# A change to a kernel

A Trainium2 kernel in raw Bass for eight cores. Each change is traced through the code before it is run; then its result is given, and at the end why.

## The inputs

From the reference program:

~~~python
kernel_name = 'mk_decoder_postln_d2_seqx_r8_97d042'
~~~

The reference program's inputs, by name, type and shape, before any split over the cores:

~~~text
x: float32 [32, 100, 256]
ctx_512: float32 [32, 1444, 64]
L0_attn_Wq: float32 [256, 256]
L0_attn_bq: float32 [256]
L0_attn_Wk: float32 [256, 256]
L0_attn_bk: float32 [256]
L0_attn_Wv: float32 [256, 256]
L0_attn_bv: float32 [256]
L0_attn_Wo: float32 [256, 256]
L0_attn_bo: float32 [256]
L0_xattn_Wq: float32 [256, 256]
L0_xattn_Wkv_expand: float32 [512, 64]
L0_xattn_Wout: float32 [256, 256]
L0_ffn_W1: float32 [1024, 256]
L0_ffn_W2: float32 [256, 1024]
L1_attn_w_norm: float32 [256]
L1_attn_w_qkv: float32 [384, 256]
L1_attn_w_out: float32 [256, 256]
L1_xattn_Wq: float32 [2048, 256]
L1_xattn_w_kc_q: float32 [16, 128, 192]
L1_xattn_w_kc_kv: float32 [16, 128, 64]
L1_xattn_W_qr: float32 [16, 192, 64]
L1_xattn_W_kr: float32 [16, 64, 64]
L1_xattn_Wo: float32 [256, 2048]
L1_ffn_w_gate: float32 [1024, 256]
L1_ffn_w_up: float32 [1024, 256]
L1_ffn_w_down: float32 [256, 1024]
~~~

## The kernel

This version passes the check below. Parts that the changes do not touch are left out, as marked.

~~~python
from contextlib import ExitStack
import numpy as np
import concourse.bass as bass
from concourse import mybir
F32 = mybir.dt.float32
F16 = mybir.dt.float16
BF16 = mybir.dt.bfloat16
ALU = mybir.AluOpType
ACT = mybir.ActivationFunctionType
AX = mybir.AxisListType
P = 128
CORES = 8
BY_BATCH = ("x", "ctx_512")
SLOTS = 4
HALF = SLOTS // 2
D = 256
DC = D // P
FF = 1024
FC = FF // P
LAT = 64
H0, HD0 = 16, 16
H1, KV1, HD1 = 32, 8, 8
HX, KX, QX, RX = 16, 128, 192, 64
QH = QX // 2
NKEY = 1444
NCH = 12
# ... lines 27 to 34 left out
HPB = 4
VROWS = P // HPB
SUM_ROW = HD0
NPIECE = 3
WSCALE = 64.0
UH = 4
UNITS = HX // UH
PAIRS = NCH // 2
CPIECE = NCH // NPIECE
# ... lines 44 to 56 left out
    return next(g for g, group in enumerate(GROUPS) if stage in group)
# ... lines 58 to 64 left out
        for stage in GROUPS[g]:
# ... lines 66 to 77 left out
def shape_constants(T):
# ... lines 79 to 92 left out
    cos1 = np.tile(np.concatenate([c, c], 1), (1, H1 + KV1)).astype(np.float32)
    sin1 = np.tile(np.concatenate([-s, s], 1), (1, H1 + KV1)).astype(np.float32)
# ... lines 95 to 102 left out
def decoder_kernel(nc, a):
    B, T, _ = a["x"].shape
    assert B == SLOTS and T <= P and HPB * T <= 512
    UQ = UH * T
    HU = UQ // 2
    with ExitStack() as ctx:
        def sb(name, shape, dt=F32):
            return ctx.enter_context(nc.sbuf_tensor(name, shape, dt))
        sems = {}
        def sem(name):
            if name not in sems:
                sems[name] = ctx.enter_context(nc.semaphore(name))
            return sems[name]
        ident = sb("ident_sb", [P, P])
        ident_b = sb("ident_b", [P, P], BF16)
        ident_h = sb("ident_h", [P, P], F16)
        ident_m = sb("ident_m", [P, P], F16)
        ones = sb("ones", [P, P])
        mhalf = sb("mhalf", [P, 1])
# ... lines 122 to 127 stand in the diff
        rows1 = sb("rows1_sb", [P, P // PART1])
        picks0 = sb("picks0_sb", [P, HPB, HD0 + 1])
        picks1 = sb("picks1_sb", [P, HPB, HD1 + 1])
        cos1 = sb("cos1_sb", [T, (H1 + KV1) * HD1])
        sin1 = sb("sin1_sb", [T, (H1 + KV1) * HD1])
# ... lines 133 to 135 left out
        w_a0 = {k: w_a0_all[:, n] for n, k in enumerate(("Wq", "Wk", "Wv", "Wo"))}
# ... lines 137 to 141 left out
        w_f0a = sb("f0_W1", [P, DC, FF])
        w_f0b = sb("f0_W2", [P, FC, D])
        w_norm = sb("w_norm_sb", [T, D])
        NQKV = (H1 + 2 * KV1) * HD1
        w_qkv_i = sb("w_qkv_i", [P, DC, NQKV], BF16)
        w_out_i = sb("w_out_i", [P, DC, D], BF16)
        w_f1g, w_f1d = w_f0a, w_f0b
        w_f1u = w_a0_all[:].rearrange("p n c e -> p (n c e)").rearrange("p (c f) -> p c f", c=DC)
# ... lines 150 to 169 left out
        score_room = sb("scores", [P, SLOTS, HPB * T])
        scores = [score_room[0:T, j].rearrange("t (h k) -> t h k", h=HPB) for j in range(SLOTS)]
# ... lines 172 to 187 left out
        w_f1s = [[parts_room[:, (2 * n + low) * DC:(2 * n + low + 1) * DC, :] for low in range(2)] for n in range(2)]
# ... lines 189 to 199 left out
        keyT_hi = [b.bitcast(F16)[:, 0:NKEY] for b in hid_room]
        q_hl = [sb(f"q_hl{i}", [P, UQ], F16) for i in range(2)]
        q_hm = [sb(f"q_hm{i}", [LAT + 1, UQ], F16) for i in range(2)]
        q_odd = [sb(f"q_odd{i}", [P, HU], F16) for i in range(2)]
        pmax = sb("pmax", [T, UH, NPIECE])
# ... lines 205 to 219 left out
        def part(rows, *shape):
# ... lines 221 to 223 left out
            views = [r[0:rows, at:at + n] for r in room]
# ... lines 225 to 228 left out
        wq_h, kckv_h, woT_h = [[w[:, lo:hi] for w in w128_h]
                               for lo, hi in ((0, D), (D, D + LAT), (D + LAT, D + LAT + D))]
# ... lines 231 to 243 left out
        def group_keys(j):
            return rot[j][:, H1 * HD1:].rearrange("t (g d) -> t g d", g=KV1).unsqueeze(2)\
                .broadcast_to([T, KV1, H1 // KV1, HD1])
# ... lines 247 to 250 left out
                    (w_out, a["L1_attn_w_out"].rearrange("(c p) e -> p c e", p=P))]
        x0_loads = [(w_x0kv, a["L0_xattn_Wkv_expand"]),
                    (w_x0q, a["L0_xattn_Wq"].rearrange("(c p) e -> p c e", p=P)),
                    (w_x0o, a["L0_xattn_Wout"].rearrange("(c p) e -> p c e", p=P))]
        f0_loads = [(w_f0a, a["L0_ffn_W1"].rearrange("(c p) e -> p c e", p=P)),
# ... lines 256 to 264 stand in the diff
        ROUND_AT = "hid_b"
        PREP_FROM = "ln3"
        PREP_TO = "out_a1"
        PREP_SLOTS = (1, 3)
        prep_points = [(stage, j) for stage, j in front_order() if j in PREP_SLOTS
# ... lines 270 to 275 stand in the diff
            eng.wait_ge(sem(name), j * R + r + 1)
        step_count = {"vector_step": 0, "pool_step": 0}
        def after_step(eng, name):
            step_count[name] += 1
            eng.wait_ge(sem(name), step_count[name])
        def need_round(eng, name, j, r, R):
            eng.wait_ge(half_sem(name, j), r * HALF + j % HALF + 1)
        FILL = {"x0_pause": 1, "oT1": 1, "ln3": 1, "normed": 2, "quant_x": 3, "quant_xT": 1, "qkv1": 1, "rope": 2, "low1": 3,
                "qT1": 1, "kT1": 1, "kT1_pause": 4, ("a1", 0, "scores"): 2, ("a1", 0, "turn"): 2, ("a1", 1, "scores"): 2,
                "quant_o": 3, "out_a1": 2}
        FILL_TURN, FILL_QUERY, FILL_MAX, FILL_ROW, FILL_CHUNK = 4, 4, 2, 4, 4
        EARLY_KEYS = {(("a1", 2 * n, "values"), SLOTS - 1): n for n in range(NPIECE)}
# ... lines 288 to 292 left out
        def need_nth(eng, name, j, tag, tags):
            if tags is XNORMS:
                eng.wait_ge(sem(name), norm_order.index((tag, j, 0)) + 1)
            else:
                eng.wait_ge(half_sem(name, j), tags.index(tag) * HALF + j % HALF + 1)
        def norm_sem(name, j):
            return sem(name) if name.startswith("xnorm") else half_sem(name, j)
        NU = SLOTS * UNITS
        NPAIR = NU * PAIRS
        SUM_OPS = PAIRS
        def added(g):
            U, p = divmod(g, PAIRS)
# ... lines 305 to 311 stand in the diff
        FFN = [("gate", 0), ("up", 0), ("gate", 1), ("up", 1)]
        def between(U, p):
# ... lines 314 to 320 stand in the diff
                uses.append([(FFN[p - 2][0], j - 1, FFN[p - 2][1])])
            if u == 2 and 0 < j < SLOTS - 1 and p == 1:
                uses.append([("down", j - 1, 0)])
            if u == UNITS - 2 and p in KEYS_AT and j < SLOTS - 1:
                uses.append([("keys", j + 1, KEYS_AT.index(p))])
            if p == 0 and u == UNITS - 2 and j + 1 < SLOTS:
                uses.append([("turn", j + 1, 0)])
            return uses
        def unit_items(g):
            U, p = divmod(g, PAIRS)
# ... lines 331 to 364 stand in the diff
            ends = [("front_end", j, 0) for j in range(SLOTS)]
            return ends[:1] + [("turn", 0, 0)] + late + [("query", 0, 0)] + ends[1:] \
                + maxima_of(0, 0, MAXIMA) + [("row", 0, 0), ("query", 1, 0)] \
                + [("chunk", 0, 0), ("chunk", 1, 0)]
        def tail():
# ... lines 370 to 374 left out
        ITEMS = opening() + [x for g in range(NPAIR) for x in unit_items(g)] + tail()
        norm_order = [item for item in ITEMS if item[0] in XNORMS]
        USES = ("keys", "query", "max", "row", "sums", "out", "flip", "gate", "up", "down", "turn")
        numbers = {x: n for n, x in enumerate(x for x in ITEMS if x[0] in USES and x[:2] != ("turn", 0))}
        BY_ACT = ("row",)
        act_count = {x: n + 1 for n, x in enumerate(x for x in numbers if x[0] in BY_ACT)}
        dve_count = {x: n + 1 for n, x in enumerate(x for x in numbers if x[0] not in BY_ACT)}
        def released(eng, item):
            if item in act_count:
                eng.wait_ge(sem("act_read"), act_count[item])
            else:
                eng.wait_ge(sem("dve_read"), dve_count[item])
        switch = ITEMS.index(("front_end", SLOTS - 1, 0))
        before, last_in, bank_of, first_use = {}, {}, {}, {}
        held = None
        FIRST_QUERY = ("query", 0, 0)
        before[FIRST_QUERY], first_use[FIRST_QUERY], bank_of[FIRST_QUERY] = [], [], SCORE[:1]
        for at, item in enumerate(ITEMS):
            if item == FIRST_QUERY:
                continue
            if item in numbers and item not in bank_of or item[0] == "out_begin":
# ... lines 396 to 409 left out
        def _(sp):
            sp.dma_start(xf_room[:], a["x"].rearrange("b t d -> t b d")).then_inc(sem("x_in"), 16)
            sp.dma_start(ctx_head[:], a["ctx_512"][:, 0:T, :].rearrange("b t d -> t b d")).then_inc(sem("x_in"), 16)
            sp.dma_start(ident[:], a["ident"]).then_inc(sem("x_in"), 16)
            def load(pairs, name):
                for dst, src in pairs:
                    sp.dma_start(dst[:], src).then_inc(sem(name), 16)
# ... lines 417 to 420 left out
            def load_head(h):
                i = h % 2
                if h >= 2:
                    sp.wait_ge(sem("head_weights_used"), h - 1)
                for dst, src in ((w128_h[i], a["head_w128"][h]), (w96_h[i], a["head_w96"][h]), (w64_h[i], a["head_w64"][h])):
                    sp.dma_start(dst, src).then_inc(sem(f"head_weights{i}"), 16)
# ... lines 427 to 430 left out
            sp.wait_ge(sem("tables_set"), 1)
            full = (KP - 1) * NCH
            for j in range(SLOTS):
                sp.dma_start(ctx_tok[j][0:KP - 1, :, :], a["ctx_512"][j, 0:full, :].rearrange("(p c) d -> p c d", c=NCH))\
                    .then_inc(sem("ctx_in"), 16)
                sp.dma_start(ctx_tok[j][KP - 1:KP, 0:LASTK, :], a["ctx_512"][j, full:NKEY, :]
# ... lines 437 to 444 stand in the diff
                for k in range(NPIECE):
                    sp.wait_ge(sem("key_again"), j * NPIECE + k + 1)
                    lo, hi = chunk_at(k * CPIECE), chunk_at((k + 1) * CPIECE)
                    sp.dma_start(keyT_hi[j][LAT:P, lo:hi], keyT_hi[j][0:LAT, lo:hi]).then_inc(sem("key_twice"), 16)
            sp.wait_ge(sem("key_ones"), 1)
            for j in range(1, SLOTS):
                need_round(sp, "a1_scores", j, H1 // HPB - 1, H1 // HPB)
                sp.dma_start(keyT_lo[j][LAT:LAT + 1, :], keyT_lo[0][LAT:LAT + 1, :]).then_inc(sem("ones_again"), 16)
            repeat_keys(1)
            for j in range(SLOTS):
                if j + 2 < SLOTS:
                    repeat_keys(j + 2)
                need(sp, "final", j)
                sp.dma_start(a["out"][j], y[j][:]).then_inc(sem("stored"), 16)
            sp.wait_ge(sem("stored"), 16 * B)
        @block.tensor
        def _(pe):
            def mm(out, lhsT, rhs, start=True, stop=True):
                return nc.tensor.matmul(out, lhsT, rhs, start=start, stop=stop)
# ... lines 464 to 466 left out
            def fill(n):
                for _ in range(2 * n):
                    mm(psum[:, ACC, 0:2 * P], ident_b[:], filler)
# ... lines 470 to 513 left out
            def attention_round(j, stage):
                tag, r, half = stage
                heads, groups, hd, picks = (H0, H0, HD0, picks0) if tag == "x0" else (H1, KV1, HD1, picks1)
# ... lines 517 to 550 left out
            def front(j, stage):
# ... lines 552 to 565 left out
                elif stage == "kv_x0":
# ... lines 567 to 570 left out
                    mm(bank[0:T, DC * T:DC * T + D], ctx_headT[j][:], w_x0kv[:, D:2 * D]).then_inc(sem("kv_x0"), 1)
# ... lines 572 to 594 left out
                elif stage in ("hid_a", "hid_b"):
                    second = stage == "hid_b"
# ... lines 597 to 601 left out
                    feature_major(bank, w_f0a, xT[j], range(second * HPB, (second + 1) * HPB)).then_inc(half_sem("hid0", j), 1)
                elif stage == "out_f0":
                    need(pe, "gelu", j)
                    project(bank[0:T, 0:D], hid[j], w_f0b, FC).then_inc(sem("out_f0"), 1)
# ... lines 606 to 626 left out
            def project_heads(out, j, first, end):
                pe.wait_ge(sem("unit_out"), j * UNITS + end * UNITS // (HX // 2))
# ... lines 629 to 648 left out
            def score_chunk(n):
                U, c = divmod(n, NCH)
                j = U // UNITS
                if c == 0:
# ... lines 653 to 656 left out
                    pe.wait_ge(sem("q_again"), U + 1)
# ... lines 658 to 663 left out
                mm(out, keyT_lo[j][:, at:at + K], q_hm[U % 2][:], False, True).then_inc(sem("chunk_scores"), 1)
            def value_pair(g):
                U, p = divmod(g, PAIRS)
                pe.wait_ge(sem("chunk_exp"), (2 * g + 2))
                if p == 0 and U >= 1:
                    pe.wait_ge(sem("context_copied"), U)
# ... lines 670 to 676 left out
            def walk(items):
                for item in items:
# ... lines 679 to 690 left out
                    elif what == "out_begin":
# ... lines 692 to 706 left out
                    elif what == "query":
                        j, u = divmod(i, UNITS)
                        if u < 2 and j == 0:
                            need(pe, "xT4_sb", j)
                        elif u < 2:
                            released(pe, ("turn", j, 0))
                        for pair in range(UH // 2):
                            h = u * UH + 2 * pair
                            last = split_product(out[:, pair * T:(pair + 1) * T],
                                                 [[score_w[:, low, c, h:h + 2, :].rearrange("p h l -> p (h l)")
                                                   for c in range(DC)] for low in range(2)], xTx[j])
                        last.then_inc(sem("work_ready"), 1)
                        if i == 0:
                            fill(FILL_QUERY)
# ... lines 721 to 734 stand in the diff
                    elif what == "row":
                        pe.wait_ge(sem("umax"), (i + 1))
                        for h in range(UH):
                            last = mm(out[LAT:LAT + 1, h * T:(h + 1) * T], umax[:, h:h + 1], ident_m[0:T, 0:T])
                        last.then_inc(sem("work_ready"), 1)
                    elif what == "sums":
# ... lines 741 to 743 left out
                        else:
                            pe.wait_ge(sem("prob_sum"), i * SUM_OPS + PAIRS - 2)
                            pe.wait_ge(sem("chunk_exp"), 2 * NPAIR)
                            parts = [psums[:, 0], psums[:, 1], prob[(NPAIR - 1) % 4][:, 0], prob[(NPAIR - 1) % 4][:, 1]]
                        for n, part_of in enumerate(parts):
                            K = KP if n < 2 else chunk_keys(NCH - 1)
                            for half in range(2):
                                last = mm(out[half * LAT:(half + 1) * LAT, 0:HU], ones[0:K, 0:LAT],
                                          part_of[0:K, half * HU:(half + 1) * HU], n == 0, n == len(parts) - 1)
# ... lines 753 to 758 left out
                    elif what in ("gate", "up"):
                        released(pe, ("flip", i, 0))
                        pe.wait_ge(sem("w_split"), SPLITS)
                        for n in range(HPB):
                            m = k * HPB + n
                            last = split_product(out[:, n * T:(n + 1) * T],
                                                 [[w[:, c, m * P:(m + 1) * P] for c in range(DC)] for w in w_f1s[what == "up"]],
                                                 xTf)
                        last.then_inc(sem("work_ready"), 1)
                    elif what == "down":
                        pe.wait_ge(sem("late_weights"), 16 * len(late_loads))
# ... lines 770 to 775 left out
            for stage, j in front_order():
                if (stage, j) == (ROUND_AT, 0):
                    pe.wait_ge(sem("wabs"), 1)
                    mm(psum[:, 3, 0:2], ones[:], wstat[:, 0:2]).then_inc(sem("wabs_sum"), 1)
# ... lines 780 to 788 left out
        def _(act):
            def run(out, in_, func=ACT.Copy, **kw):
                return nc.scalar.activation(out, in_, func, **kw)
            def measure_weights():
                act.wait_ge(sem("a1_weights"), 16 * len(a1_loads))
                run(wtmp, w_qkv[:], ACT.Abs, accum_out=wstat[:, 0:1]).then_inc(sem("wabs_qkv"), 1)
                act.wait_ge(sem("wabs_qkv"), 1)
                run(wtmp[:, :, 0:D], w_out[:], ACT.Abs, accum_out=wstat[:, 1:2]).then_inc(sem("wabs"), 1)
            def prepare_head(n):
# ... lines 798 to 800 left out
                if third == 0:
                    act.wait_ge(sem("qrkr"), h + 1)
                    run(qrkr[i].rearrange("p c d -> p (c d)"), psum[0:QH, 1, 0:2 * LAT]).then_inc(sem("qrkr_sb"), 1)
                elif third == 1:
                    act.wait_ge(sem("cqk"), h + 1)
                    run(cqk[i], psum[:, 1, 2 * LAT:3 * LAT]).then_inc(sem("cqk_sb"), 1)
# ... lines 807 to 815 left out
            def front(j, stage):
                bank = front_bank[j]
                if isinstance(stage, tuple):
                    tag, r, half = stage
                    R, hd = (H0 // HPB, HD0) if tag == "x0" else (H1 // HPB, HD1)
                    if half == "values":
                        need_round(act, tag + "_values", j, r, R)
                        run(outT[j], bank[:, PVC:PVC + T]).then_inc(half_sem(tag + "_outT", j), 1)
                    elif half != "scores":
                        need_round(act, tag + "_turned", j, r, R + 1)
                        if half == "turn":
                            run(probsT[j][:], bank[0:T, 0:HPB * T].rearrange("p (h t) -> p h t", h=HPB), ACT.Exp,
                                scale=hd ** -0.5).then_inc(half_sem(tag + "_exp", j), 1)
# ... lines 829 to 833 left out
                elif stage in ("xT0", "xT1", "oT1", "xT2"):
# ... lines 835 to 837 left out
                    run(xT[j][:], two(bank)).then_inc(sem(stage + "_sb"), 1)
                elif stage == "qk0":
                    need(act, "qk0", j)
                    for n, bias in enumerate((0, 1)):
                        for c in range(DC):
                            z = bank[:, (n * DC + c) * T:(n * DC + c + 1) * T]
                            run(expq[j][:, n, c, :], z, ACT.Exp, bias=b_a0[:, bias, c:c + 1])
                            last = run(reluq[j][:, n, c, :], z, ACT.Relu, bias=b_a0[:, bias, c:c + 1])
                    last.then_inc(sem("exp_relu"), 1)
                elif stage == "kv_x0":
                    need(act, "kv_x0", j)
                    act.wait_ge(sem("tables_set"), 1)
                    run(kT0[j][:], two(bank)).then_inc(sem("kT0"), 1)
                    run(vaug[j][:, :, 0:HD0], bank[0:T, DC * T:DC * T + D].rearrange("p (h d) -> p h d", h=H0))\
                        .then_inc(sem("x0_v"), 1)
                elif stage == "q_x0":
                    need(act, "q_x0", j)
                    run(qT[j][:], two(bank)).then_inc(sem("x0_qT"), 1)
                elif stage == "hid_b":
                    if j % 2 == 1:
                        for i in (j - 1, j):
                            need(act, "grid", i)
                            run(hid[i][:], hid[i][:], ACT.Gelu_apprx_tanh).then_inc(sem("gelu"), 1)
                elif stage == "normed":
                    need(act, "ln3", j)
                    run(normed[j][:], xf[j][:], ACT.Square, accum_out=stat[j][:, 10:11]).then_inc(sem("squares"), 1)
                elif stage in ("quant_xT", "quant_oT"):
                    need(act, stage, j)
                    run(quantT[j][:], two(bank.bitcast(BF16))).then_inc(sem(stage + "_sb"), 1)
                elif stage == "rope":
                    need(act, "rotated", j)
                    q = rot[j][:, 0:H1 * HD1].rearrange("t (h d) -> t h d", d=HD1)
                    for s in (0, 2):
                        run(qparts[j][:, :, s, :], q)
                    for s in (0, 1):
                        last = run(kparts[j][:, :, s, :].rearrange("t (g r) d -> t g r d", g=KV1), group_keys(j))
                    last.then_inc(sem("high1"), 1)
                elif stage == "qT1":
# ... lines 876 to 881 stand in the diff
                    run(keyT_hi[j][0:LAT, lo:hi], w[0:LAT, 0:hi - lo]).then_inc(sem("key_again"), 1)
                    return
                run(keyT_hi[j][0:LAT, lo:hi], w[0:LAT, 0:hi - lo])
                run(keyT_hi[j][LAT:P, lo:hi], w[0:LAT, 0:hi - lo]).then_inc(sem("key_again"), 1)
            def early_keys(k):
# ... lines 887 to 889 left out
            def exp_chunk(n):
# ... lines 891 to 896 left out
                run(prob[g % 4][0:K, s, :], psum[0:K, SCORE[n % len(SCORE)], 0:UQ], ACT.Exp).then_inc(sem("chunk_exp"), 1)
            def walk(items):
                for item in items:
# ... lines 900 to 904 left out
                    elif what == "context":
                        act.wait_ge(sem("pairs_used"), (i + 1) * PAIRS)
                        u = i % UNITS
                        run(ctxn[u // 2][:, u % 2 * HU:(u % 2 + 1) * HU], psum[:, ACC, 0:HU]).then_inc(sem("context_copied"), 1)
                    elif what in ("ln5_end", "final_end"):
# ... lines 910 to 920 stand in the diff
                    elif what in ("turn", "keys", "query", "flip", "gate", "row"):
                        act.wait_ge(sem("work_ready"), numbers[item] + 1)
                        w = work_bank(item)
                        if what == "turn":
                            run(xTx[i][:, :, 0:T], two(w)).then_inc(sem("x_high"), 1)
                        elif what == "row":
                            run(q_hm[i % 2][LAT:LAT + 1, :], w[LAT:LAT + 1, 0:UQ]).then_inc(sem("act_read"), 1)
                        elif what == "keys":
                            copy_keys(i, k, w)
                        elif what == "query":
                            even, odd = w[0:LAT, 0:HU], w[LAT:P, 0:HU]
                            run(q_hl[i % 2][0:LAT, 0:HU], even, scale=1.0 / WSCALE)
                            run(q_odd[i % 2][LAT:P, :], odd, scale=1.0 / WSCALE)
                            run(q_hl[i % 2][0:LAT, HU:UQ], odd, scale=1.0 / WSCALE).then_inc(sem("q_high"), 1)
                        elif what == "flip":
                            run(xTf[:, :, 0:T], two(w)).then_inc(sem("f_high"), 1)
                        else:
                            run(fhid[:, k, :], w[:, 0:HPB * T], ACT.Tanh, scale=0.5 / WSCALE).then_inc(sem("tanh"), 1)
            for stage, j in front_order():
                if (stage, j) == (ROUND_AT, 0):
                    measure_weights()
                front(j, stage)
                if (stage, j) in PREPARE:
# ... lines 944 to 949 stand in the diff
            V = nc.vector
            dve.wait_ge(sem("x_in"), 48)
            dve.wait_ge(sem("tables"), 16 * len(table_loads))
            V.tensor_copy(ident_b[:], ident[:])
            V.tensor_copy(ident_h[:], ident[:])
            V.tensor_scalar(ident_m[:], ident[:], -1.0, None, ALU.mult)
            V.tensor_copy(mask[:], causal[:].unsqueeze(1).broadcast_to([T, HPB, T])).then_inc(sem("tables_made"), 1)
            def round_weights():
                dve.wait_ge(sem("wabs_sum"), 1)
                V.tensor_scalar(wstat[:, 2:3], psum[:, 3, 0:1], 1.0 / (D * NQKV), EPS, ALU.mult, ALU.max)
                V.tensor_scalar(wstat[:, 3:4], psum[:, 3, 1:2], 1.0 / (D * D), EPS, ALU.mult, ALU.max)\
# ... lines 961 to 963 left out
                V.tensor_scalar(wstat[:, 6:8], wstat[:, 2:4], 1.0 / 127.0, None, ALU.mult).then_inc(sem("wscale"), 1)
                dve.wait_ge(sem("wscale"), 3)
                dve.wait_ge(sem("wabs"), 1)
                for n, (w, wi, width) in enumerate(((w_qkv, w_qkv_i, NQKV), (w_out, w_out_i, D))):
                    t = wtmp[:, :, 0:width]
                    V.tensor_scalar(t, w[:], wstat[:, 4 + n:5 + n], MAGIC, ALU.mult, ALU.add).then_inc(sem("wround"), 1)
                    dve.wait_ge(sem("wround"), 3 * n + 1)
                    V.tensor_scalar(t, t, MAGIC, -1.0, ALU.subtract, ALU.max).then_inc(sem("wround"), 1)
# ... lines 972 to 974 left out
            def variance(j, tag, tags, name, t, st):
                V.bn_stats(st[:, 0:6], t[:]).then_inc(sem("vector_step"), 1)
                after_step(dve, "vector_step")
                V.bn_aggr(st[:, 6:8], st[:, 0:6]).then_inc(norm_sem(name + "_var", j), 1)
            def normalise(j, tag, tags, name, out, t, st):
                need_nth(dve, name + "_rstd", j, tag, tags)
                V.tensor_scalar(out[:], t[:], st[:, 6:7], st[:, 9:10], ALU.subtract, ALU.mult).then_inc(sem(tag), 1)
# ... lines 982 to 986 left out
            def attention_round(j, stage):
                tag, r, half = stage
                heads, hd = (H0, HD0) if tag == "x0" else (H1, HD1)
# ... lines 990 to 992 left out
                if half == "scores":
# ... lines 994 to 996 left out
                    V.tensor_tensor(scores[j][:], raw, rowmax[j][:].unsqueeze(2).broadcast_to([T, HPB, T]),
                                    ALU.subtract).then_inc(half_sem(tag + "_shifted", j), 1)
# ... lines 999 to 1008 left out
            def quantise(pair, src, col, tag):
# ... lines 1010 to 1019 left out
                V.tensor_scalar(both[:, :, 5:6], both[:, :, 4:5], 127.0, None, ALU.mult).then_inc(sem("vector_step"), 1)
# ... lines 1021 to 1025 left out
                for j in pair:
                    V.tensor_scalar(quant[j][:], src[j][:], MAGIC, 127.0, ALU.subtract, ALU.min).then_inc(sem(tag), 1)
            def front(j, stage):
# ... lines 1029 to 1035 left out
                elif stage == "v0":
                    need(dve, "v0", j)
                    need(dve, "phi", j)
                    for c in range(DC):
                        V.scalar_tensor_tensor(out=kv0[j][:, c, :], in0=bank[:, c * T:(c + 1) * T],
                                               scalar=b_a0[:, 2, c:c + 1], in1=reluq[j][:, 1, c, :],
                                               op0=ALU.add, op1=ALU.mult).then_inc(sem("phi_v"), 1)
# ... lines 1043 to 1059 left out
                elif stage in ("hid_a", "hid_b"):
                    half = int(stage == "hid_b")
# ... lines 1062 to 1085 left out
                elif stage == "rope":
                    need(dve, "rot_sin", j)
                    n = (H1 + KV1) * HD1
                    V.tensor_tensor(qkv[j][:, 0:n], qkv[j][:, 0:n], cos1[:], ALU.mult).then_inc(sem("vector_step"), 1)
# ... lines 1090 to 1098 left out
                elif stage == "kT1":
                    need(dve, "kT1", j)
                    V.tensor_copy(kpartsT[j][:], bank.bitcast(F16)[:, 0:H1 // HPB * T].rearrange("p (r t) -> p r t", t=T))\
                        .then_inc(sem("kT1_sb"), 1)
# ... lines 1103 to 1106 left out
                elif stage == "out_a1":
                    need(dve, "out_a1", j)
                    V.scalar_tensor_tensor(out=xf[j][:], in0=bank[0:T, 0:D], scalar=stat[j][:, 11:12],
                                           in1=xf[j][:], op0=ALU.mult, op1=ALU.add).then_inc(sem("vector_step"), 1)
                    after_step(dve, "vector_step")
                    variance(j, "ln4", NORMS, "norm", xf[j], stat[j])
            def prepare_head(n):
                h, third = divmod(n, 3)
                if third == 2:
                    dve.wait_ge(sem("head_high"), h + 1)
                    V.scalar_tensor_tensor(out=score_w[:, 1, :, h, :], scalar=WSCALE, in1=score_w[:, 0, :, h, :],
                                           in0=psum[:, 3, D:D + DC * LAT].rearrange("p (c d) -> p c d", c=DC),
                                           op0=ALU.mult, op1=ALU.subtract).then_inc(sem("head_stored"), 1)
# ... lines 1120 to 1124 left out
            def lower_keys(j, k, w):
                dve.wait_ge(sem("key_again"), j * NPIECE + k + 1)
                lo, hi = chunk_at(k * CPIECE), chunk_at((k + 1) * CPIECE)
                return V.tensor_tensor(keyT_lo[j][0:LAT, lo:hi], w[0:LAT, 0:hi - lo], keyT_hi[j][0:LAT, lo:hi],
                                       ALU.subtract)
            def walk(items):
                for item in items:
# ... lines 1132 to 1140 left out
                    elif what == "gate":
                        need(dve, "tanh", i, k, 2)
                        V.scalar_tensor_tensor(out=fhid[:, k, :], in0=fhid[:, k, :], scalar=1.0, in1=w[:, 0:HPB * T],
                                               op0=ALU.add, op1=ALU.mult).then_inc(sem("dve_read"), 1)
                    elif what == "up":
                        released(dve, ("gate", i, k))
                        V.scalar_tensor_tensor(out=fhid[:, k, :], in0=w[:, 0:HPB * T], scalar=0.5 / WSCALE ** 2, in1=fhid[:, k, :],
                                               op0=ALU.mult, op1=ALU.mult)\
                            .then_inc(sem("dve_read"), 1)
                    elif item == ("turn", 0, 0):
                        need(dve, "x_high", i)
                        lower(xTx[i], front_bank[0]).then_inc(sem("xT4_sb"), 1)
                    elif what == "turn":
                        need(dve, "x_high", i)
                        lower(xTx[i], w).then_inc(sem("dve_read"), 1)
# ... lines 1156 to 1166 stand in the diff
                    elif what == "keys":
                        lower_keys(i, k, w).then_inc(sem("dve_read"), 1)
                    elif what == "query":
                        dve.wait_ge(sem("q_high"), (i + 1))
                        for part, high, at in ((w[0:LAT, 0:HU], q_hl[i % 2][0:LAT, 0:HU], 0),
                                               (w[LAT:P, 0:HU], q_odd[i % 2][LAT:P, :], HU)):
                            low = V.scalar_tensor_tensor(out=q_hl[i % 2][LAT:P, at:at + HU], in0=part, scalar=1.0 / WSCALE,
                                                         in1=high, op0=ALU.mult, op1=ALU.subtract)
                        low.then_inc(sem("dve_read"), 1)
                        V.tensor_copy(q_hm[i % 2][0:LAT, :], q_hl[i % 2][0:LAT, :]).then_inc(sem("q_again"), 1)
                    elif what == "max":
# ... lines 1178 to 1184 stand in the diff
                            released(dve, item)
                            V.tensor_reduce(umax[:], pmax[:], AX.X, ALU.max).then_inc(sem("umax"), 1)
                    elif what == "sums":
                        if i >= 1:
                            dve.wait_ge(sem("unit_out"), i)
                        V.reciprocal(drec[:], w[:, 0:HU]).then_inc(sem("dve_read"), 1)
                        released(dve, item)
                        dve.wait_ge(sem("context_copied"), (i + 1))
                        u = i % UNITS
                        c = ctxn[u // 2][:, u % 2 * HU:(u % 2 + 1) * HU]
                        V.tensor_tensor(c, c, drec[:], ALU.mult).then_inc(sem("unit_out"), 1)
                    elif what == "out":
                        V.tensor_tensor(x[i][:], w[0:T, 0:D], x[i][:], ALU.add).then_inc(sem("dve_read"), 1)
                        released(dve, item)
# ... lines 1199 to 1213 left out
            walk(ITEMS)
        @block.gpsimd
        def _(pool):
            G = nc.gpsimd
            G.memset(ones[:], 1.0)
# ... lines 1219 to 1224 stand in the diff
                G.memset(qparts[j][:], 0.0)
                G.memset(kparts[j][:], 0.0)
            G.memset(ctx_room[:], 0.0).then_inc(sem("tables_set"), 1)
            pool.wait_ge(sem("tables"), 16 * len(table_loads))
            def root(j, tag, tags, name, st):
                need_nth(pool, name + "_var", j, tag, tags)
                G.tensor_tensor(st[:, 8:9], st[:, 7:8], eps[0:T, :], ALU.add).then_inc(sem("pool_step"), 1)
                after_step(pool, "pool_step")
                if tags is NORMS:
                    G.tensor_tensor(st[:, 9:10], st[:, 8:9], mhalf[0:T, :], ALU.pow).then_inc(norm_sem(name + "_rstd", j), 1)
                    return
                G.tensor_tensor(st[:, 9:10], st[:, 8:9], mhalf[0:T, :], ALU.pow).then_inc(sem("pool_step"), 1)
                after_step(pool, "pool_step")
                G.tensor_tensor(st[:, 10:11], st[:, 6:7], st[:, 9:10], ALU.mult).then_inc(sem("pool_step"), 1)
                after_step(pool, "pool_step")
                G.tensor_tensor(st[:, 11:12], st[:, 10:11], minus[0:T, :], ALU.mult).then_inc(norm_sem(name + "_rstd", j), 1)
            def block_keys(j, tag, r):
                heads, rows, blocks, keysT = (H0, rows0, kblock, kT0) if tag == "x0" else (H1, rows1, kblock1, kpartsT)
                per = rows.shape[1] // HPB
                if r >= 2:
                    need_round(pool, tag + "_scores", j, r - 2, heads // HPB)
                at = r % per * HPB
                G.tensor_tensor(blocks[j][:, r % 2, :, :],
                                keysT[j][:, r // per:r // per + 1, :].broadcast_to([P, HPB, T]),
                                rows[:, at:at + HPB].unsqueeze(2).broadcast_to([P, HPB, T]), ALU.mult)\
                    .then_inc(half_sem(tag + "_kblock", j), 1)
            def front(j, stage):
                if isinstance(stage, tuple):
                    tag, r, half = stage
                    if half == "scores" and r + 1 < (H0 if tag == "x0" else H1) // HPB:
# ... lines 1255 to 1258 left out
                elif stage in ("out_a0", "out_x0", "out_f0", "out_a1"):
                    tag = {"out_a0": "ln1", "out_x0": "ln2", "out_f0": "ln3", "out_a1": "ln4"}[stage]
                    root(j, tag, NORMS, "norm", stat[j])
                elif stage == "normed":
                    need(pool, "squares", j)
                    G.tensor_tensor(stat[j][:, 12:13], stat[j][:, 10:11], per_d[0:T, :], ALU.mult)\
                        .then_inc(sem("pool_step"), 1)
                    after_step(pool, "pool_step")
                    G.tensor_tensor(stat[j][:, 14:15], stat[j][:, 12:13], eps[0:T, :], ALU.add)\
                        .then_inc(sem("pool_step"), 1)
                    after_step(pool, "pool_step")
                    G.tensor_tensor(stat[j][:, 13:14], stat[j][:, 14:15], mhalf[0:T, :], ALU.pow)\
                        .then_inc(sem("rms"), 1)
                elif stage == "qkv1":
                    need(pool, "qkv1_sb", j)
                    n = (H1 + KV1) * HD1
# ... lines 1275 to 1277 left out
                    half = HD1 // 2
                    G.tensor_tensor(r3[:, :, 0:half], q3[:, :, half:HD1], s3[:, :, 0:half], ALU.mult)
                    G.tensor_tensor(r3[:, :, half:HD1], q3[:, :, 0:half], s3[:, :, half:HD1], ALU.mult)\
                        .then_inc(sem("rot_sin"), 1)
                    G.tensor_copy(vaug[j][:, 0:KV1, 0:HD1], qkv[j][:, n:].rearrange("t (g d) -> t g d", g=KV1))\
                        .then_inc(sem("a1_v"), 1)
# ... lines 1284 to 1289 stand in the diff
                if n == 0:
                    pool.wait_ge(sem("ctx_in"), 32 * SLOTS)
                    pool.wait_ge(sem("rotary"), 16 * len(rotary_loads))
                    if j > 0:
                        need(pool, "keys_rotated", j - 1)
                    G.tensor_tensor(keyrot[:, :, 0:half], ctx_tok[j][:, :, half:LAT], sx[:, :, 0:half], ALU.mult)
                elif n == 1:
                    G.tensor_tensor(keyrot[:, :, half:LAT], ctx_tok[j][:, :, 0:half], sx[:, :, half:LAT], ALU.mult)\
                        .then_inc(sem("keyrot"), 1)
                elif n == 2:
                    need(pool, "keyrot", j)
                    G.tensor_tensor(ctx_tok[j][:], ctx_tok[j][:], cosx[:].rearrange("p (c d) -> p c d", c=NCH),
                                    ALU.mult).then_inc(sem("key_cos"), 1)
                else:
                    need(pool, "key_cos", j)
                    G.tensor_tensor(key[j][:], ctx_tok[j][:], keyrot[:], ALU.add).then_inc(sem("keys_rotated"), 1)
            def add_probabilities(g):
                U, p = divmod(g, PAIRS)
                if p == 0 or g == NPAIR - 1:
                    return
                pool.wait_ge(sem("chunk_exp"), (2 * g + 2))
                if g > 1:
                    pool.wait_ge(sem("prob_sum"), (U * SUM_OPS + p - 1))
                K = chunk_keys(2 * p)
                old = prob[(g - 1) % 4] if p == 1 else psums
                G.tensor_tensor(psums[0:K, :, :], old[0:K, :, :], prob[g % 4][0:K, :, :], ALU.add)\
                    .then_inc(sem("prob_sum"), 1)
                if p == PAIRS - 1:
                    pool.wait_ge(sem("prob_sum"), (U * SUM_OPS + p))
                    if U >= 1:
                        pool.wait_ge(sem("work_ready"), numbers[("sums", U - 1, 0)] + 1)
                    G.tensor_tensor(ptotal[0:KP, :], psums[0:KP, 0, :], psums[0:KP, 1, :], ALU.add)\
                        .then_inc(sem("prob_sum"), 1)
            def walk(items):
                for item in items:
# ... lines 1325 to 1330 left out
                        add_probabilities(i)
                    elif what in ("ln5", "final"):
                        root(i, what, XNORMS, "xnorm", xstat[i])
            pieces = [(j, n) for j in range(SLOTS) for n in range(4)]
            for stage, slot in front_order():
# ... lines 1336 to 1341 stand in the diff
    from concourse.bass_utils import run_bass_kernel_spmd as _run
    v = {k: np.asarray(a) for k, a in inputs.items()}
    T = v["x"].shape[1]
    for k in ("L0_attn_Wq", "L0_attn_Wk", "L0_attn_Wv", "L0_attn_Wo", "L0_xattn_Wq", "L0_xattn_Wkv_expand",
              "L0_xattn_Wout", "L0_ffn_W1", "L0_ffn_W2", "L1_attn_w_qkv", "L1_attn_w_out", "L1_xattn_Wo",
              "L1_ffn_w_gate", "L1_ffn_w_up", "L1_ffn_w_down"):
# ... lines 1348 to 1362 left out
    for name, arr in v.items():
# ... lines 1364 to 1375 left out
~~~

## The check

Each version is built for the chip and then run in the instruction-level simulator with its race detector on. The run must end, and the outputs must be finite and agree with the reference within bounds. A version can fail by a data race, a semaphore race, a deadlock, NaN or inf, wrong values, a read of memory that it has not written, or a refusal by the build. The simulator fills memory that was never written with NaN and refuses most reads of bytes that still belong to an earlier tile.

## Change 1, to the kernel above

~~~diff
--- before.py
+++ after.py
@@ -122,6 +122,7 @@
         eps = sb("eps", [P, 1])
         per_d = sb("per_d", [P, 1])
         minus = sb("minus", [P, 1])
+        scale = sb("scale", [P, 1])
         causal = sb("causal_sb", [T, T])
         mask = sb("mask", [T, HPB, T], BF16)
         rows0 = sb("rows0_sb", [P, P // HD0])
@@ -256,9 +257,9 @@
                     (w_f0b, a["L0_ffn_W2"].rearrange("(c p) e -> p c e", p=P))]
         rotary_loads = [(cosx, a["cosx"]), (sinx, a["sinx"]), (cos1, a["cos1"]), (sin1, a["sin1"]),
                         (w_norm, a["L1_attn_w_norm"].to_broadcast([T, D]))]
-        late_loads = [(w_f1g[:], a["L1_ffn_w_gate"].rearrange("(c p) e -> p c e", p=P)),
-                      (w_f1u, a["L1_ffn_w_up"].rearrange("(c p) e -> p c e", p=P)),
-                      (w_f1d[:], a["L1_ffn_w_down"].rearrange("(c p) e -> p c e", p=P))]
+        gate_up_loads = [(w[:, c, :], a[name].rearrange("(c p) e -> p c e", p=P)[:, c, :])
+                         for w, name in ((w_f1g, "L1_ffn_w_gate"), (w_f1u, "L1_ffn_w_up")) for c in range(DC)]
+        late_loads = [(w_f1d[:], a["L1_ffn_w_down"].rearrange("(c p) e -> p c e", p=P))]
         ROTATE_AT = [FRONT[FRONT.index(first) + n] for first in (("x0", H0 // HPB - 1, "turn"), ("a1", 0, "turn"))
                      for n in range(4)]
         ROTATE_STEPS = range(6, 30, 3)
@@ -270,6 +271,14 @@
                        and FRONT.index(PREP_FROM) <= FRONT.index(stage) < FRONT.index(PREP_TO)]
         PREPARE = {prep_points[n * len(prep_points) // (3 * HX)]: n for n in range(3 * HX)}
         assert len(PREPARE) == 3 * HX
+        SPLITS = 2 * DC * 2
+        SPLIT_IN = {(("a1", r, "scores"), SLOTS - 1): r for r in range(H1 // HPB)}
+        assert len(SPLIT_IN) == SPLITS
+        def split_piece(n):
+            which, c, half = n // (2 * DC), n // 2 % DC, n % 2
+            lo, hi = half * FF // 2, (half + 1) * FF // 2
+            return [w_f1s[which][low][:, c, lo:hi] for low in range(2)] + [(w_f1g, w_f1u)[which][:, c, lo:hi]]
+        LATE_AFTER = 2
         def half_sem(name, j):
             return sem(f"{name}_{'ab'[j // HALF]}")
         def need(eng, name, j, r=0, R=1):
@@ -305,7 +314,8 @@
             return U * SUM_OPS + max(p, 1)
         EARLY_HEADS = HX // 2 // UNITS * (UNITS - 1)
         MAXIMA = UH // 2 * NPIECE
-        MAX_AT = (0, 1, 3, 4, MAXIMA, MAXIMA, MAXIMA)
+        MAX_GROUP = 2
+        MAX_AT = (0, 2, 4, 4, MAXIMA, MAXIMA, MAXIMA)
         def maxima_of(U, lo, hi):
             return [("max", U, k) for k in range(lo, hi)]
         KEYS_AT = (0, 2, 4)
@@ -314,7 +324,7 @@
             uses = []
             j, u = divmod(U, UNITS)
             if U + 1 < NU:
-                uses += [maxima_of(U + 1, k, k + 1) for k in range(MAX_AT[p], MAX_AT[p + 1])]
+                uses += [maxima_of(U + 1, k, k + MAX_GROUP) for k in range(MAX_AT[p], MAX_AT[p + 1], MAX_GROUP)]
             if u == 1 and j > 0 and p == 1:
                 uses.append([("flip", j - 1, 0)])
             if u == 1 and 0 < j < SLOTS - 1 and 1 < p <= 1 + len(FFN):
@@ -331,34 +341,31 @@
             j, u = divmod(U, UNITS)
             uses = between(U, p)
             chunks = [("chunk", n, 0) for n in (2 * g + 2, 2 * g + 3) if n < NU * NCH]
-            late = [("out_begin", j, 0)] if g == NPAIR - 2 else []
-            if g in SPLIT_AT:
-                late.append(("split", SPLIT_AT.index(g), 0))
+            late = [("out_begin", j, 0)] if g == NPAIR - 1 else []
             if g in ROTATE_STEPS:
                 late.append(("rotate", 0, HALF * 4 + ROTATE_STEPS.index(g)))
             everything = [use for group in uses for use in group]
             pairs = [("pair", g - 1, 0), ("pair", g, 0)] if p % 2 else []
             if p < PAIRS - 1:
-                first, second, rest = uses[0] if uses else [], uses[1] if len(uses) > 1 else [], \
-                    [use for group in uses[2:] for use in group]
-                items = first + chunks + second if p == 0 else chunks[:1] + first + chunks[1:] + second + pairs
+                first, rest = uses[0] if uses else [], [use for group in uses[1:] for use in group]
+                if p == 0:
+                    items = first + chunks
+                elif p == 1:
+                    items = chunks + pairs + first
+                else:
+                    items = chunks + first + pairs
                 items += [("sums", U - 1, 0)] if p == 3 and U >= 1 else []
                 items += rest
                 items += [("query", U + 2, 0)] if p == PAIRS - 2 and U + 2 < NU else []
                 items += late
             else:
                 items = [("row", U + 1, 0)] if U + 1 < NU else []
+                items += pairs
                 items += [("out", j - 1, 0)] if u == 0 and j > 0 else []
-                items += pairs + chunks[:1] + [("context", U, 0)] + chunks[1:] + everything + late
+                items += chunks[:1] + [("context", U, 0)] + chunks[1:] + everything + late
             if j > 0 and (u, p) in NORM_AT and (j < SLOTS - 1 or NORM_AT[u, p].startswith("ln5")):
                 items.append((NORM_AT[u, p], j - 1, 0))
             return items
-        SPLITS = 2 * DC * 2
-        SPLIT_AT = [u * PAIRS + p for u in range(UNITS) for p in (PAIRS - 2, PAIRS - 1)]
-        def split_piece(n):
-            which, c, half = n // (2 * DC), n // 2 % DC, n % 2
-            lo, hi = half * FF // 2, (half + 1) * FF // 2
-            return [w_f1s[which][low][:, c, lo:hi] for low in range(2)] + [(w_f1g, w_f1u)[which][:, c, lo:hi]]
         NORM_AT = {(0, 5): "ln5", (1, 0): "ln5_end", (2, 2): "final", (2, 4): "final_end"}
         def opening():
             late = [("front", j, stage) for stage in LATE for j in range(HALF, SLOTS)]
@@ -437,8 +444,12 @@
                              .rearrange("(p c) d -> p c d", c=LASTK)).then_inc(sem("ctx_in"), 16)
             for h in range(2, HX):
                 load_head(h)
-            for j in (HALF - 1, SLOTS - 1):
-                need(sp, "out_f0", j)
+                n = h - LATE_AFTER
+                if n == 0:
+                    for j in (HALF - 1, SLOTS - 1):
+                        need(sp, "out_f0", j)
+                if 0 <= n < len(gate_up_loads):
+                    sp.dma_start(*gate_up_loads[n]).then_inc(sem("gate_up_weights"), 16)
             for dst, src in late_loads:
                 sp.dma_start(dst, src).then_inc(sem("late_weights"), 16)
             def repeat_keys(j):
@@ -721,14 +732,14 @@
                     elif what == "max":
                         j = i // UNITS
                         if k == 0:
-                            released(pe, ("query", i, 0))
+                            pe.wait_ge(sem("q_high"), i + 1)
                             if i % UNITS == 0 and j > 0:
                                 pe.wait_ge(sem("key_twice"), 16 * NPIECE * j)
                         heads, piece = k // NPIECE, k % NPIECE
                         lo, hi = chunk_at(piece * CPIECE), chunk_at((piece + 1) * CPIECE)
-                        for s in range(2):
-                            h = 2 * heads + s
-                            last = mm(out[0:T, s, 0:hi - lo], q_hl[i % 2][:, h * T:(h + 1) * T], keyT_hi[j][:, lo:hi])
+                        for s, q in enumerate((q_hl, q_odd)):
+                            rows = slice(s * LAT, (s + 1) * LAT)
+                            last = mm(out[0:T, s, 0:hi - lo], q[i % 2][rows, heads * T:(heads + 1) * T], keyT_hi[j][rows, lo:hi])
                         last.then_inc(sem("work_ready"), 1)
                         if i == 0:
                             fill(FILL_MAX)
@@ -876,6 +887,11 @@
                     need(act, "qT1", j)
                     run(qpartsT[j][:], bank.bitcast(F16)[:, 0:H1 // HPB * T].rearrange("p (r t) -> p r t", t=T))\
                         .then_inc(sem("qT1_sb"), 1)
+            def split_high(n):
+                high, low, w = split_piece(n)
+                need(act, "kT1_sb", SLOTS - 1)
+                act.wait_ge(sem("gate_up_weights"), 16 * len(gate_up_loads))
+                run(high, w, scale=WSCALE).then_inc(sem("w_high"), 1)
             def copy_keys(j, k, w):
                 lo, hi = chunk_at(k * CPIECE), chunk_at((k + 1) * CPIECE)
                 if j > 0:
@@ -910,11 +926,6 @@
                         tag, t = ("ln5", x[i]) if what == "ln5_end" else ("final", y[i])
                         need_nth(act, "xnorm_rstd", i, tag, XNORMS)
                         run(y[i][:], t[:], ACT.Identity, scale=xstat[i][:, 9:10], bias=xstat[i][:, 11:12]).then_inc(sem(tag), 1)
-                    elif what == "split":
-                        high, low, w = split_piece(i)
-                        need(act, "kT1_sb", SLOTS - 1)
-                        act.wait_ge(sem("late_weights"), 16 * len(late_loads))
-                        run(high, w, scale=WSCALE).then_inc(sem("w_high"), 1)
                     elif item == ("turn", 0, 0):
                         act.wait_ge(sem("xT4"), 1)
                         run(xTx[0][:, :, 0:T], two(front_bank[0])).then_inc(sem("x_high"), 1)
@@ -944,6 +955,8 @@
                     prepare_head(PREPARE[stage, j])
                 if (stage, j) in EARLY_KEYS:
                     early_keys(EARLY_KEYS[stage, j])
+                if (stage, j) in SPLIT_IN:
+                    split_high(SPLIT_IN[stage, j])
             walk(ITEMS)
         @block.vector
         def _(dve):
@@ -1156,11 +1169,6 @@
                     elif what == "flip":
                         need(dve, "f_high", i)
                         lower(xTf[:], w).then_inc(sem("dve_read"), 1)
-                    elif what == "split":
-                        dve.wait_ge(sem("w_high"), i + 1)
-                        high, low, w = split_piece(i)
-                        V.scalar_tensor_tensor(out=low, in0=w, scalar=WSCALE, in1=high, op0=ALU.mult, op1=ALU.subtract)\
-                            .then_inc(sem("w_split"), 1)
                     elif what == "down":
                         V.tensor_tensor(y[i][:], w[0:T, 0:D], y[i][:], ALU.add).then_inc(sem("dve_read"), 1)
                         released(dve, item)
@@ -1178,7 +1186,7 @@
                         heads, piece = k // NPIECE, k % NPIECE
                         if k == 0 and i > 0:
                             dve.wait_ge(sem("umax"), i)
-                        V.tensor_reduce(pmax[:, 2 * heads:2 * heads + 2, piece:piece + 1],
+                        V.tensor_reduce(pmax[:, heads:UH:UH // 2, piece:piece + 1],
                                         w[0:T, :, 0:chunk_at((piece + 1) * CPIECE) - chunk_at(piece * CPIECE)],
                                         AX.X, ALU.max).then_inc(sem("dve_read"), 1)
                         if k == MAXIMA - 1:
@@ -1219,6 +1227,7 @@
             G.memset(mhalf[:], -0.5)
             G.memset(eps[:], EPS)
             G.memset(minus[:], -1.0)
+            G.memset(scale[:], WSCALE)
             G.memset(per_d[:], 1.0 / D).then_inc(sem("constants_set"), 1)
             for j in range(SLOTS):
                 G.memset(vaug[j][:], 1.0)
@@ -1284,6 +1293,13 @@
                 elif stage == "kT1":
                     need(pool, "kT1_sb", j)
                     block_keys(j, "a1", 0)
+            def split_low(n):
+                high, low, w = split_piece(n)
+                need(pool, "w_high", n)
+                pool.wait_ge(sem("gate_up_weights"), 16 * len(gate_up_loads))
+                G.tensor_tensor(w, w, scale[:].broadcast_to([P, FF // 2]), ALU.mult).then_inc(sem("pool_step"), 1)
+                after_step(pool, "pool_step")
+                G.tensor_tensor(low, w, high, ALU.subtract).then_inc(sem("w_split"), 1)
             def rotate_keys(j, n):
                 half = LAT // 2
                 sx = sinx[:].rearrange("p (c d) -> p c d", c=NCH)
@@ -1336,6 +1352,8 @@
                 front(slot, stage)
                 if slot == HALF - 1 and stage in ROTATE_AT:
                     rotate_keys(*pieces[ROTATE_AT.index(stage)])
+                if (stage, slot) in SPLIT_IN:
+                    split_low(SPLIT_IN[stage, slot])
             walk(ITEMS)
 def kernel(**inputs):
     import concourse.bacc as _bacc
~~~

### Trace

1. Hunks in order.
 - `scale` [P,1] F32 is added.
 - `late_loads` splits: four `gate_up_loads` (gate c=0,1, then up c=0,1) and one down load.
 - `SPLITS`, `SPLIT_IN`, `split_piece` and `LATE_AFTER` appear earlier in the function.
 - `MAX_GROUP`, `MAX_AT`, `between` and `unit_items` are reordered. `out_begin` moves to NPAIR-1 and the `split` items go.
 - SP waits on `out_f0` inside the head loop and issues the gate/up DMAs on `gate_up_weights`.
 - PE `max` waits on `q_high` and uses 64-row operands from `q_hl` and `q_odd`.
 - ACT gains `split_high`, DVE loses its split, `pmax` gets a strided output, and Pool gains a memset of `scale` and `split_low`.

2. Loads on SP. The loop gives h=2..5 → n=0..3, four DMAs, so `gate_up_weights` ends at 64, and both waits ask `16 * len(gate_up_loads)` = 64. Partial counts of several DMAs are unsafe by the Trainium skill's DMA page (Why a DMA increments its semaphore by 16), but 64 is the full sum. `w_f1g` is `w_f0a`, and `w_f1u` lies over `w_a0_all`. `need(sp, "out_f0", 3)` asks for 4, and PE runs `hid_a`, `hid_b` and the a0 stages of each slot before its `out_f0`. The old readers are finished. The down load comes later still, and PE asks for 16 on `late_weights`, which matches one load.

3. Can the earlier DMA hit other users of those bytes? The head weights could not share them: the old loads ran while heads 14 and 15 might still be in use, guarded only by `out_f0` for that memory. The `wtmp` work on DVE sits at `hid_b` slot 0; if its room overlapped, `out_f0` of slot 3 needs `gelu`, which needs `grid` from DVE later in its order. The room definitions are left out, so nothing further is claimed.

4. Can SP block itself? `load_head(3)` now stands behind `out_f0` ≥ 4. Head 3 begins at n=9 of 48 preparation points. From `ln3` to `out_a1` there are about ten stages, then 24 round stages, then a few, on slots 1 and 3: around 74 points, so n=9 lies near point 13. If the slots go together, slot 3 has passed `out_f0` at point 0 or 1. If slot 1 ran more than twelve stages ahead, PE would stall first. `front_order` is left out, so no cycle is shown; this remains an open risk.
 The last gate/up DMA follows `load_head(5)`, which asks `head_weights_used` ≥ 4, so head 3. Its last third, n=11, lies near point 16. `("a1", 0, "scores")` of slot 3 has about twenty points before it, so ACT's wait there comes after its own share of head 3.

5. Split destination. `parts_room[:, (2n+low)*DC ...]` is eight rows of FF=1024 values, the size of four slots of `qparts` and `kparts` (32·4·8 = 1024 each, if four parts are kept). The last readers are the PE transposes. `need(act, "kT1_sb", SLOTS - 1)` asks for 4, and DVE raises it after PE's slot 3 transposes, with earlier PE work complete in order. This stage precedes a1 round 0 and closes the write-after-read. Pool's write of `low` comes after `w_high`, so it inherits that order.

6. `split_low` for n=0: ACT reads `w`, writes `high` and raises `w_high` to 1. Pool waits for 1, scales `w` in place, bumps `pool_step`, waits through `after_step`, then writes `low` = w − high. Does scaling in place spoil another reader? Each piece n covers its own table, c and half, and ACT has read it before `w_high`. n=5: which=1, c=0, half=1, the up table's columns 512..1023. n=7 is the last, giving `w_split` 8, as PE's `SPLITS` asks. Multiplying by 64 is exact, so the result equals the removed DVE formula. The counter `pool_step` is incremented and waited in Pool program order. All operands are SBUF. `scale` is written by Pool before the memset that raises `constants_set`; PE waits for that, and the chain `kT1`, `kT1_sb`, `w_high` brings it back to Pool.

7. Does Pool stalling make a cycle? Pool at round r issues `block_keys` r+1 first, then waits `w_high` ≥ r+1. ACT reaches the same stage, where its `scores` branch does nothing, and its `split_high` waits only `kT1_sb` and DMA. Earlier ACT work needs only earlier Pool work. `SPLIT_IN` has 8 entries and `SPLITS` is 8, so the assert holds. Whether `LATE` moves a late a1 round of slot 3 out of the loop is in left-out lines; `prep_points` ranges over the stages up to `out_a1` in `front_order()`, which speaks against it.

8. `max` operands. ACT writes `q_hl[0:LAT, 0:HU]` (even heads) and `q_odd[LAT:P]` (odd heads), then a third copy raises `q_high`. PE waits `q_high` ≥ i+1, so both are written. DVE's concurrent write is `q_hl[LAT:P]`, disjoint from the rows 0:64 now read. For s=1, rows 64:128 of `q_odd` meet rows 64:128 of `keyT_hi`, both starting at partition 64. Columns `heads*T` reach 2T = HU. The outputs go to index s, separate banks by the size (a piece is near 484 columns), so the PSUM page's rule against two row tiles in one bank is not touched by this pair.

9. Key rows. For j=0, ACT writes both halves of `keyT_hi` in its front loop, before the `q_high` it raises. For j>0, `key_twice` ≥ 48j covers the DMA copy, and that DMA waited on `key_again`, which covers rows 0:64.

10. Was the removed `released(query)` needed elsewhere? `q_odd[i%2]` is rewritten for i+2 after `work_ready` of query i+2. PE issues that at p=4 of unit i, after maxima i and the last chunks of i, and `score_chunk` waited `q_again` ≥ i+1, which follows DVE's read. The query's PSUM bank goes through `before`, whose filling is left out; a max that takes the query's bank would need its release there.

11. Values. Column blocks are even 0,1 then odd 2,3. `heads:UH:UH // 2` gives 0,2 and 1,3, matching s=0 and s=1. The low query part is dropped from the maximum only; the same shift enters every score and the sum, so it cancels.

12. Item order. `MAX_AT` with step 2 gives k=0,1 at p=0; 2,3 at p=1; 4,5 at p=3. All six come before `row` at p=5. Pairs at odd p need chunks 2g and 2g+1, issued at step g−1, so moving them earlier is satisfied. At p=5 pairs still precede `context`. At g=95 `out_begin` follows `sums` 14 at p=3, and `unit_out` 15 is what six early heads require. The last unit has no maxima, and `uses[0]` is guarded.

13. Weighing: no printed line shows a fault. The riskiest new access is the early split write into `parts_room`, closed by `need(act, "kT1_sb", SLOTS - 1)`; the remaining doubts are the unseen front order behind SP's earlier wait and the unseen bank bookkeeping. The forecast is a pass.

Verdict before the run: it passes the check (chance of passing: 80 in 100).

### Result

The version passed the check.

## Why change 1 passed

A near version deadlocked:

~~~text
DeadlockException: Deadlock detected!
simulate(): machine quiescent with 41 timeline(s) still parked — deadlock:
  core 0 I-111: parked on SemWait { wait: SyncWait { sync_type: semaphore, id: 111, ant_name: Some("head_weights_used"), wait_mode: sem_ge_imm, wait_value: Some(6), wait_reg: None }, receive_overhead_ns: 0 }
  core 0 I-1189: parked on SemWait { wait: SyncWait { sync_type: semaphore, id: 188, ant_name: Some("a1_exp_a"), wait_mode: sem_ge_imm, wait_value: Some(3), wait_reg: None }, receive_overhead_ns: 12 }
[cut]
~~~

From that version to this one (the hunks that bear on the fault; one other is left out):

~~~diff
--- before.py
+++ after.py
@@ -258,7 +258,7 @@
         rotary_loads = [(cosx, a["cosx"]), (sinx, a["sinx"]), (cos1, a["cos1"]), (sin1, a["sin1"]),
                         (w_norm, a["L1_attn_w_norm"].to_broadcast([T, D]))]
-        late_loads = [(w_f1g[:], a["L1_ffn_w_gate"].rearrange("(c p) e -> p c e", p=P)),
-                      (w_f1u, a["L1_ffn_w_up"].rearrange("(c p) e -> p c e", p=P)),
-                      (w_f1d[:], a["L1_ffn_w_down"].rearrange("(c p) e -> p c e", p=P))]
+        gate_up_loads = [(w[:, c, :], a[name].rearrange("(c p) e -> p c e", p=P)[:, c, :])
+                         for w, name in ((w_f1g, "L1_ffn_w_gate"), (w_f1u, "L1_ffn_w_up")) for c in range(DC)]
+        late_loads = [(w_f1d[:], a["L1_ffn_w_down"].rearrange("(c p) e -> p c e", p=P))]
         ROTATE_AT = [FRONT[FRONT.index(first) + n] for first in (("x0", H0 // HPB - 1, "turn"), ("a1", 0, "turn"))
                      for n in range(4)]
@@ -279,4 +279,5 @@
             lo, hi = half * FF // 2, (half + 1) * FF // 2
             return [w_f1s[which][low][:, c, lo:hi] for low in range(2)] + [(w_f1g, w_f1u)[which][:, c, lo:hi]]
+        LATE_AFTER = 2
         def half_sem(name, j):
             return sem(f"{name}_{'ab'[j // HALF]}")
@@ -444,6 +445,10 @@
             for h in range(2, HX):
                 load_head(h)
-            for j in (HALF - 1, SLOTS - 1):
-                need(sp, "out_f0", j)
+                n = h - LATE_AFTER
+                if n == 0:
+                    for j in (HALF - 1, SLOTS - 1):
+                        need(sp, "out_f0", j)
+                if 0 <= n < len(gate_up_loads):
+                    sp.dma_start(*gate_up_loads[n]).then_inc(sem("gate_up_weights"), 16)
             for dst, src in late_loads:
                 sp.dma_start(dst, src).then_inc(sem("late_weights"), 16)
@@ -886,5 +891,5 @@
                 high, low, w = split_piece(n)
                 need(act, "kT1_sb", SLOTS - 1)
-                act.wait_ge(sem("late_weights"), 16 * len(late_loads))
+                act.wait_ge(sem("gate_up_weights"), 16 * len(gate_up_loads))
                 run(high, w, scale=WSCALE).then_inc(sem("w_high"), 1)
             def copy_keys(j, k, w):
~~~

The weakest place is the new ACT wait inside the front loop. `split_high` runs first at `("a1", 0, "scores")` of slot 3 and holds ACT until the gate and up weights land, while SP's later loads still need heads prepared by ACT and the engines that wait on it.

In the near version `split_high` waited for `late_weights` at `16 * len(late_loads)` = 48. SP issued those three loads only after the loop up to `load_head(15)`. The message shows SP's side: `head_weights_used` ≥ 6 is the wait in `load_head(7)`. `a1_exp_a` ≥ 3 is round 1 of slot 0, an exponential that ACT would issue after the blocked split if the left-out `front_order` takes the slots together. ACT's own parked line is cut, but SP still stood in front of all three loads, so ACT cannot have passed its first split. The cycle is: ACT waits for the loads, SP waits for a head, and the head waits for ACT.

Here `LATE_AFTER = 2` puts the four gate and up loads after `load_head(2)` to `load_head(5)`, and ACT waits for `gate_up_weights` = 64. Besides `tables_set`, which Pool raises at its start, and the `out_f0` waits, whose stage comes before the split, the last of them needs only `head_weights_used` ≥ 4. The near run had passed `load_head(6)`, so that count had reached 5 before the stall. The down load alone stays behind all heads, and only the walk waits for it. The rule that decides, that a wait must not precede on its engine the work its signal depends on, comes from the code and the message.

On a chip. No chip run of this version is shown, and a pass in the simulator leaves that open.

The trace in hindsight. The forecast was right. Step 4 decided it: it followed `load_head(5)` to `head_weights_used` ≥ 4 and set head 3's last third, near point 16, before the first split, near point 20. Those point counts rested on the left-out `front_order`, and the step left the risk open; step 13 ranked the `parts_room` write above it. The pass settles, for the simulator, step 4's doubt about slot order, step 7's about `LATE` and step 10's about the bank bookkeeping. Steps 3 and 5 also leaned on left-out room definitions, and step 7 on the left-out `block_keys` call.

To carry over. When a wait for loaded weights moves earlier on an engine that also helps free the loader's buffers, list every wait the loading queue meets before that load and check that each is met by work ahead of the new wait.
